# Transformer layer with normalised linear attention and Strassen gated feed-forward

A Trainium2 kernel in raw Bass for eight cores, and a series of changes to it. Each change is traced through the code, then its result is given.

Each core handles two sequences of 2048 tokens in 32 chunks of 128. The vector and scalar engines normalise each chunk and split it into two bf16 halves; the tensor engine forms key, value and query projections from these halves in PSUM banks. The attention result is added to the sum of the input and the normalised input, normalised again by the `y_` steps, and stored as seven operand blocks per 1024 tokens. A seven-product Strassen scheme then forms the gated hidden layer, and a second one forms the down projection. Every SBUF buffer has a hand-chosen address, many of them overlap, and beyond the order of each engine's own queue the ordering comes from the tokens that `Prog` turns into semaphore waits, kept in lists such as `npfree`, `nxfree` and `hrfree`.

## The kernel

This version passes the check below. Parts that the changes do not touch are left out, as marked.

~~~python
import numpy as np
import concourse.bass as bass
import concourse.mybir as mybir
from concourse.bass_utils import run_bass_kernel_spmd
F32 = mybir.dt.float32
BF16 = mybir.dt.bfloat16
I32 = mybir.dt.int32
AF = mybir.ActivationFunctionType
AX = mybir.AxisListType
OP = mybir.AluOpType
NCORES = 8
T = 2048
D = 1024
HID = 3072
NSEQ = 2
TOK = NSEQ * T
NCH = TOK // 128
CPS = T // 128
NDT = D // 128
NHC = HID // 128
NBLK = TOK // 512
NPAIR = NHC // 2
NSB = TOK // 1024
EPS = 1e-5
QS = 1.0 / 127.0
KB = 1024
SEQ = (3, 2, 6, 1, 5, 4, 7)
BANK = {3: "P", 2: "Q", 1: "R", 5: "P", 4: "Q", 7: "R", 6: "T"}
ASUM = {1: (11, 22, OP.add), 2: (21, 22, OP.add), 5: (11, 12, OP.add),
        6: (21, 11, OP.subtract), 7: (12, 22, OP.subtract)}
BSUM = {1: (11, 22, OP.add), 3: (12, 22, OP.subtract), 4: (21, 11, OP.subtract),
        6: (11, 12, OP.add), 7: (21, 22, OP.add)}
APLAIN = {3: 11, 4: 22}
BPLAIN = {2: 11, 5: 22}
APLACE = {1: 0, 2: 1, 5: 2, 6: 3, 7: 4, 3: 5, 4: 6}
BPLACE = {1: 0, 3: 1, 4: 2, 6: 3, 7: 4, 2: 5, 5: 6}
WBLOCK = {11: 5, 22: 6, 12: 7, 21: 8}
class Prog:
    ENGINES = ("sync", "gpsimd", "vector", "scalar", "tensor")
    SIGNAL = {"tensor": "te", "vector": "dv", "scalar": "ac", "gpsimd": "po"}
    def __init__(self, nc):
        self.nc = nc
        self.queue = {e: [] for e in self.ENGINES}
        self.count = {}
        self.handle = {}
        for name in self.SIGNAL.values():
            self._sem(name)
    def _sem(self, name):
        if name not in self.handle:
            self.handle[name] = self.nc.semaphore(name).__enter__()
            self.count[name] = 0
        return self.handle[name]
    def _bump(self, name, by):
        h = self._sem(name)
        self.count[name] += by
        return h, (name, self.count[name])
    def op(self, eng, fn, *after, signal=True):
        if not signal:
            self.queue[eng].append((_flat(after), fn, None, 0))
            return None
        h, tok = self._bump(self.SIGNAL[eng], 1)
        self.queue[eng].append((_flat(after), fn, h, 1))
        return tok
    def dma(self, eng, sem, out, in_, *after):
        h, tok = self._bump("d_" + sem, 16)
        self.queue[eng].append((_flat(after), lambda e: e.dma_start(out=out, in_=in_), h, 16))
        return tok
    def bump_dma(self, name):
        return self._bump("d_" + name, 16)
    def put(self, eng, fn, h, after):
        self.queue[eng].append((_flat(after), fn, h, 16))
# ... lines 72 to 100 left out
    def __init__(self, n):
        self.n = n
        self.free = [[] for _ in range(n)]
def build():
    nc = bass.Bass("TRN2", target_bir_lowering=False)
    def din(name, shape, dt=F32):
        return nc.dram_tensor(name, shape, dt, kind="ExternalInput").ap()
    def scratch(name, shape, dt):
        return nc.dram_tensor(name, shape, dt, kind="Internal").ap()
# ... lines 110 to 119 left out
    out_hbm = nc.dram_tensor("out", [TOK, D], F32, kind="ExternalOutput").ap()
# ... lines 121 to 129 left out
    arena = nc.alloc_sbuf_tensor("arena", [128, 207 * KB], mybir.dt.uint8)
    base = nc.lookup_mloc(arena).addr
    def A(name, shape, dt, kb):
        return nc.alloc_sbuf_tensor_at(name, shape, dt, offset=base + int(kb * KB)).ap()
    ident = A("ident_f", [128, 128], F32, 0)
# ... lines 135 to 162 left out
    nb = A("nb", [128, 4, 512], F32, 44.5)
    nsum = A("nsum", [128, 2, 512], F32, 116.5)
    npr_kept = A("npr", [128, 2, 2, 512], BF16, 120.5)
    npr_q = A("npr_q", [128, 2, 2, 512], BF16, 124.5)
    npr_f = A("npr_f", [128, 2, 2, 512], BF16, 192.5)
    wb = [A(f"wb{i}", [128, 9, 512], BF16, kb) for i, kb in enumerate((160.5, 169.5, 16.5))]
    wsl = [A(f"w{i}", [128, 2, NDT, D], BF16, 52.5 + 32 * i) for i in range(2)]
    stage = A("stage", [128, 2, D], F32, 116.5)
    acc = A("acc", [128, D], F32, 124.5)
    xt = A("xt", [128, 8, 2, NDT, 128], BF16, 128.5)
    x1 = A("x1", [128, 2, D], F32, 160.5)
    wkst = A("wkst", [128, NDT, D], F32, 84.5)
    t1 = A("t1", [128, D], F32, 168.5)
    hl1 = A("hl1", [128, 2, D], BF16, 172.5)
    bk_bc = A("bk_bc", [128, D], F32, 176.5)
    bv_bc = A("bv_bc", [128, D], F32, 180.5)
    m_bc = A("m_bc", [128, NSEQ, D], F32, 184.5)
    kl = A("kl", [128, 3, D], F32, 192.5)
    qs = A("qs", [128, 3, 512], F32, 192.5)
    nx = [A(f"nx{i}", [128, 4, 2, 4, 128], BF16, kb) for i, kb in
          enumerate((160.5, 168.5, 176.5, 184.5, 84.5, 92.5, 100.5, 66.5, 74.5, 128.5))]
    ring = [A(f"ring{i}", [128, 7, 4, 128], BF16, kb) for i, kb in enumerate((108.5, 198.5, 52.5, 59.5))]
    hf = A("hf", [128, 4, 512], F32, 136.5)
    ps = A("ps", [128, 2, 3, 512], F32, 144.5)
    gt = [A(f"gt{i}", [128, 512], F32, kb) for i, kb in enumerate((124.5, 126.5, 156.5, 158.5))]
    hb = A("hb", [128, 4, NPAIR, 128], F32, 16.5)
    hsum = [A(f"hsum{i}", [128, NPAIR, 128], F32, kb) for i, kb in enumerate((192.5, 160.5))]
    hring = [A(f"hr{i}", [128, NPAIR, 2, 128], BF16, kb)
             for i, kb in enumerate((8, 116.5, 128.5, 74.5, 198.5, 108.5, 66.5))]
    wdn = [A(f"wdn{i}", [128, NPAIR, 512], BF16, kb)
           for i, kb in enumerate((40.5, 168.5, 180.5, 84.5, 96.5, 52.5, 136.5))]
    h1 = [A(f"h1{i}", [128, D], F32, kb) for i, kb in enumerate((80.5, 124.5))]
    ost = [A(f"ost{i}", [128, 512], F32, kb) for i, kb in enumerate((134.5, 166.5, 156.5, 158.5))]
    def xbuf(i):
        return x0[:, i, :] if i < 2 else x1[:, i - 2, :]
    pb = [nc.alloc_psum_tensor(f"pb{i}", [128, 512], F32).ap() for i in range(8)]
    pbb = [pb[6 + v].bitcast(BF16) for v in range(2)]
    P = Prog(nc)
    pfree = [[] for _ in range(8)]
    turn = [0]
    def next_bank():
        i = turn[0] % 4
        turn[0] += 1
        return i
    def mm(out, lhsT, rhs, start, stop, *after, signal=False):
        return P.op("tensor", lambda e: e.matmul(out, lhsT, rhs, start=start, stop=stop,
                                                 skip_group_check=True), *after, signal=signal)
    def group(pairs, *after, bank=None, every=0, step=None):
        i = next_bank() if bank is None else bank
        tok = None
        for n, (lhsT, rhs) in enumerate(pairs):
# ... lines 214 to 219 left out
    def dve(fn, *after):
        return P.op("vector", fn, *after)
    def act(fn, *after):
        return P.op("scalar", fn, *after)
    def pool(fn, *after):
        return P.op("gpsimd", fn, *after)
    xs = Slots(4)
    xtok = {}
    def load_x(c, i):
        xtok[c] = P.dma("sync", f"x{i}", xbuf(i), x_in[c * 128:(c + 1) * 128, :], xs.free[i])
# ... lines 230 to 234 left out
    bfree = [[], []]
    def moments(src, dst, i, *after):
        a = dve(lambda e: e.bn_stats(out=bst[:, i, 0:6], in_=src[:, 0:512]), *after, bfree[i])
        b = dve(lambda e: e.bn_stats(out=bst[:, i, 6:12], in_=src[:, 512:1024]))
        g = dve(lambda e: e.bn_aggr(out=dst[:, 0:2],
                                    in_=bst[:, i, :].rearrange("p (g x) -> p g x", x=6)), a, b)
        bfree[i] = [g]
        return g
    def stats(c, i):
# ... lines 244 to 246 left out
        v = dve(lambda e: e.tensor_scalar(out=s[:, 3:4], in0=s[:, 1:2], scalar1=1.0 + EPS,
                                          scalar2=EPS * EPS, op0=OP.mult, op1=OP.add))
        r = act(lambda e: e.activation(out=s[:, 4:6], in_=s[:, 2:4], func=AF.Sqrt), v)
        q = dve(lambda e: e.reciprocal(out=s[:, 6:8], in_=s[:, 4:6]), r)
        n = dve(lambda e: e.tensor_scalar(out=s[:, 8:10], in0=s[:, 6:8], scalar1=s[:, 0:1],
# ... lines 252 to 254 left out
    tbuf = (t0, t1)
    hlbuf = (hl0, hl1)
    tfree = [[], []]
    hlfree = [[], []]
    def normal(src, scale, shift, j, *after):
        t, hl = tbuf[j], hlbuf[j]
        a = act(lambda e: e.activation(out=t, in_=src, func=AF.Identity, bias=shift, scale=scale),
                *after, tfree[j])
        b = act(lambda e: e.copy(hl[:, 0], t), a, hlfree[j])
        d = dve(lambda e: e.tensor_sub(out=hl[:, 1], in0=t, in1=hl[:, 0]), b, hlfree[j])
        tfree[j] = [d]
        return a, (b, d)
    def turned(j, ready, i, *after):
        hl = hlbuf[j]
        h, tok = P.bump_dma(f"tr{i}")
        P.put("sync", lambda e: e.dma_start_transpose(out=xt[:, i].rearrange("p v a b -> p (v a) b"),
                                                      in_=hl.rearrange("p v d -> p (v d)")),
              h, [ready, *after])
        hlfree[j] = [tok]
        return [tok]
    def turned_first(j, ready, i):
        hl = hlbuf[j]
        out = []
        for v in range(2):
            for k in range(NDT):
                tok = P.op("tensor", lambda e, v=v, k=k: e.transpose(
                    pbb[v][:, k * 128:(k + 1) * 128], hl[:, v, k * 128:(k + 1) * 128], identb),
                    *((ready[v], c_idb, pfree[6 + v]) if k == 0 else ()), signal=k == NDT - 1)
            m = act(lambda e, v=v: e.copy(xt[:, i, v].rearrange("p a b -> p (a b)"), pbb[v]), tok)
            pfree[6 + v] = [m]
            out.append(m)
        hlfree[j] = [tok]
        return out
    stg = Slots(2)
    nst = [0]
    accfree = []
    wfree = [[], []]
    def weight_pair(w, slot, k, buf, ld):
        hi = act(lambda e: e.activation(out=wsl[slot][:, 0, k, :], in_=buf, func=AF.Copy,
                                        scale=g_col[:, k:k + 1]), ld, c_g, wfree[slot])
        lo = dve(lambda e: e.scalar_tensor_tensor(out=wsl[slot][:, 1, k, :], in0=buf,
                                                  scalar=g_col[:, k:k + 1], in1=wsl[slot][:, 0, k, :],
                                                  op0=OP.mult, op1=OP.subtract), hi)
        wtok[w].append(lo)
    def weight_sum(w, k, buf, ld):
        if k == 0:
            a = dve(lambda e: e.tensor_scalar_mul(out=acc, in0=buf, scalar1=b_col[:, 0:1]),
                    ld, c_b, accfree)
        else:
            a = dve(lambda e: e.scalar_tensor_tensor(out=acc, in0=buf, scalar=b_col[:, k:k + 1],
                                                     in1=acc, op0=OP.mult, op1=OP.add),
                    ld, wsum[w])
        wsum[w] = a
    def weight_tile(w, slot, k):
        i = nst[0] % 2
        nst[0] += 1
        buf = stage[:, i, :]
        ld = P.dma("sync", f"stg{i}", buf, w_in[w][k], stg.free[i])
        weight_sum(w, k, buf, ld)
        weight_pair(w, slot, k, buf, ld)
        stg.free[i] = [wtok[w][-1]]
    wsum = {}
    wtok = {w: [] for w in "qkv"}
    def bias_row(w, dst, src, banks=(None, None)):
        nonlocal accfree
        ld = P.dma("sync", "brow" + w, dst, src.partition_broadcast(128))
        out = []
        for h in range(2):
            hs = slice(h * 512, (h + 1) * 512)
            i, tok = group([(ones, acc[:, hs])], c_ones, wsum[w], bank=banks[h])
            m = dve(lambda e, i=i, hs=hs: e.tensor_add(out=dst[:, hs], in0=dst[:, hs], in1=pb[i]),
                    tok, ld)
            pfree[i] = [m]
            out.append(m)
        accfree = [tok]
        return out
# ... lines 331 to 341 left out
    def project(w, slot, tile, h, *after, bank=None):
        hs = slice(h * 512, (h + 1) * 512)
        pairs = []
        for k in range(NDT):
            for a, b in ((0, 0), (0, 1), (1, 0)):
                pairs.append((tile[:, a, k, :], wsl[slot][:, b, k, hs]))
        return group(pairs, wtok[w][-1], *after, bank=bank)
# ... lines 349 to 353 left out
    NPIECE = 3 * NPAIR
    def piece_load(n):
        i = n % 3
        src = wgu_in[n // 2, n % 2] if n < 2 * NPAIR else wd_in[n - 2 * NPAIR]
        wbl[n] = P.dma("gpsimd", f"wb{i}", wb[i][:, 5:9, :].rearrange("p a b -> p (a b)"), src, wbs.free[i])
    def piece_sum(n):
        buf = wb[n % 3]
        sums, place = (ASUM, APLACE) if n < 2 * NPAIR else (BSUM, BPLACE)
        wbsum[n] = [dve(lambda e, m=m, a=a, b=b, op=op: e.tensor_tensor(
            out=buf[:, place[m], :], in0=buf[:, WBLOCK[a], :], in1=buf[:, WBLOCK[b], :], op=op),
            wbl[n], wbs.free[n % 3]) for m, (a, b, op) in sums.items()]
    def piece_store(n):
# ... lines 366 to 370 left out
        else:
            t = P.dma("sync", f"wbs{i}", s_wd[:, :, n - 2 * NPAIR, :].transpose([1, 0, 2]), wb[i][:, 0:7, :],
                      wbsum[n])
            wd_st[n - 2 * NPAIR] = t
        wbs.free[i] = [t]
    xts = Slots(8)
    xstore = {}
    xready = {}
    kls = Slots(3)
    klk = {}
    kstore = {}
    def load_k(c):
        i = c % 3
        klk[c] = P.dma("sync", f"kl{i}", kl[:, i, :], s_k[c * 128:(c + 1) * 128, :], kstore[c], kls.free[i])
    def load_xt(n, c):
        i = n % 8
        xready[c] = [P.dma("sync", f"xl{i}", xt[:, i].rearrange("p v a b -> p (v a b)"), s_xT[c],
                           xstore[c], xts.free[i])]
    sready = {}
    nready = {}
    kfree = [[], []]
    mready = {}
    mbc = {}
    mcols = {}
    kmtok = {}
    c_bk = None
    def prep_a(c):
        sready[c] = stats(c, c % 4)
    def prep_b(c):
        s = st[:, c, :]
        a, nready[c] = normal(xbuf(c % 4), s[:, 7:8], s[:, 9:10], c % 2, sready[c][0])
        xs.free[c % 4] = [a]
    def prep_c(c):
        i = c % 8
        xready[c] = turned(c % 2, nready[c], i, xts.free[i]) if c else turned_first(0, nready[c], i)
        xstore[c] = P.dma("gpsimd", f"xst{i}", s_xT[c],
                          xt[:, i].rearrange("p v a b -> p (v a b)"), xready[c])
    def max_columns(s):
        out = []
        for h in range(2):
            i = 6 + h
            for j in range(4):
                k = 4 * h + j
                tok = P.op("tensor", lambda e, i=i, j=j, k=k: e.transpose(
                    pb[i][:, j * 128:(j + 1) * 128], kmax[:, s, k * 128:(k + 1) * 128], ident),
                    *((kmtok[s], c_id, pfree[i]) if j == 0 else ()), signal=j == 3)
            m = dve(lambda e, i=i, h=h: e.tensor_reduce(
                out=mcol[:, s, 4 * h:4 * h + 4], in_=pb[i].rearrange("p (a b) -> p a b", b=128),
                axis=AX.X, op=OP.max), tok)
            pfree[i] = [m]
            out.append(m)
        mready[s] = tok
        mcols[s] = out
    def max_row(s):
        tr = P.op("tensor", lambda e: e.transpose(pb[6][0:NDT, 0:128], mcol[:, s, :], ident),
                  mcols[s], pfree[6])
        m = dve(lambda e: e.tensor_copy(out=mrow[:, s, :], in_=pb[6][0:NDT, 0:128]), tr)
        pfree[6] = [m]
        d = P.dma("sync", f"mst{s}", s_m[s].rearrange("(k p) -> k p", p=128), mrow[:, s, :], m)
        mbc[s] = P.dma("sync", f"mld{s}", m_bc[:, s, :], s_m[s].partition_broadcast(128), d)
    wkl = []
    for k in range(NDT):
        wkl.append(P.dma("sync", f"wk{k}", wkst[:, k, :], w_in["k"][k]))
        if k in (1, 3, 5):
            load_x(k // 2 + 1, k // 2 + 1)
    prep_a(0)
    c_idb = dve(lambda e: e.tensor_copy(out=identb, in_=ident), c_id)
    prep_b(0)
    for k in range(2):
        weight_pair("k", 0, k, wkst[:, k, :], wkl[k])
    prep_c(0)
    first = [next_bank(), next_bank()]
    for k in range(NDT):
        if k >= 2:
            weight_pair("k", 0, k, wkst[:, k, :], wkl[k])
        if k == 3:
            prep_a(1)
            prep_b(1)
        for h in range(2):
            for n, (a, b) in enumerate(((0, 0), (0, 1), (1, 0))):
                tok = mm(pb[first[h]], xt[:, 0, a, k, :], wsl[0][:, b, k, h * 512:(h + 1) * 512],
                         k == 0 and n == 0, k == NDT - 1 and n == 2,
                         *((wtok["k"][k], xready[0]) if n == 0 else ()),
                         signal=k == NDT - 1 and n == 2)
                if tok is not None:
                    first[h] = (first[h], tok)
# ... lines 457 to 459 left out
    for k in range(NDT):
        weight_sum("k", k, wkst[:, k, :], wkl[k])
    early = {0: first, 1: [project("k", 0, xt[:, 1], h, xready[1]) for h in range(2)]}
    prep_c(2)
    prep_a(3)
# ... lines 465 to 472 left out
    for c in range(NCH):
# ... lines 474 to 480 left out
        for h in range(2):
            hs = slice(h * 512, (h + 1) * 512)
            pi, tok = early[c][h] if c in early else project("k", 0, xt[:, i], h, xready[c])
            m = dve(lambda e, pi=pi, hs=hs, c=c: e.tensor_add(
                out=kst[:, c % 2, hs], in0=pb[pi], in1=bk_bc[:, hs]), tok, c_bk, kfree[c % 2])
            pfree[pi] = [m]
            ev.append(m)
            if h == 0 and 3 <= c and c + 1 < NCH:
                prep_c(c + 1)
        xts.free[i] = [tok, xstore[c]]
        klast = tok
        if c % CPS == 0:
            kmtok[s] = dve(lambda e, s=s, c=c: e.tensor_copy(out=kmax[:, s, :], in_=kst[:, c % 2, :]),
                           ev)
        else:
            kmtok[s] = dve(lambda e, s=s, c=c: e.tensor_max(
                out=kmax[:, s, :], in0=kmax[:, s, :], in1=kst[:, c % 2, :]), ev, kmtok[s])
        kstore[c] = P.dma("gpsimd", f"kst{c % 2}", s_k[c * 128:(c + 1) * 128, :], kst[:, c % 2, :], ev)
        kfree[c % 2] = [kstore[c], kmtok[s]]
        if 4 <= c < 4 + 2 * NDT and c % 2 == 0:
            weight_tile("v", 1, (c - 4) // 2)
        if c == 4 + 2 * NDT:
            c_bv = bias_row("v", bv_bc, bv_in)
        if c == CPS + 1:
            max_columns(0)
        if c == CPS + 2:
            max_row(0)
        if c == CPS + 6:
            z = dve(lambda e: e.memset(att, 0.0))
            z1 = dve(lambda e: e.memset(att[0:64, :, :, 128:129], 1.0), z)
            c_att = dve(lambda e: e.memset(att[64:128, :, :, 129:130], 1.0), z1)
        if c >= NCH - 4:
            load_xt(32 + c - NCH + 4, c - NCH + 4)
    load_k(0)
    load_k(1)
    wfree[0] = [klast]
    ekfree = [[kstore[NCH - 2], kstore[NCH - 1]], [kstore[NCH - 2], kstore[NCH - 1]]]
    vfree = [[], []]
    esfree = []
    estok = None
    ekready = {}
    vready = {}
    attready = {}
    def exps(c):
        nonlocal estok, esfree
        s, i, j = c // CPS, c % 3, c % 2
        a = dve(lambda e: e.tensor_sub(out=kl[:, i, :], in0=kl[:, i, :], in1=m_bc[:, s, :]),
                klk[c], mbc[s])
        b = act(lambda e: e.activation(out=ek[:, j, :], in_=kl[:, i, :], func=AF.Exp), a, ekfree[j])
        kls.free[i] = [b]
        if c % CPS == 0:
            estok = pool(lambda e: e.tensor_copy(out=esum, in_=ek[:, j, :]), b, esfree)
        else:
            estok = pool(lambda e: e.tensor_add(out=esum, in0=esum, in1=ek[:, j, :]), b, estok)
        ekready[c] = (b, estok)
# ... lines 536 to 559 left out
    def attend_done(s, last):
# ... lines 561 to 563 left out
        for n in range(2):
            for q in range(2):
# ... lines 566 to 571 left out
                out.append(m)
            pfree[b0 + n] = [out[-2], out[-1]]
        attready[s] = out
    exps(0)
    kend = [klast, kfree[0], kfree[1], tfree, hlfree, ev, xs.free]
    for i in range(3):
        wbs.free[i] = kend
    piece_load(0)
    c_bq = None
    for c in range(NCH):
# ... lines 582 to 584 left out
        if c + 2 < NCH:
            load_k(c + 2)
        ev = []
        for h in range(2):
            hs = slice(h * 512, (h + 1) * 512)
            pi, tok = project("v", 1, xt[:, i], h, xready[c])
            if c == 0 and h == 0:
                max_columns(1)
                vfree = [[mready[0], mready[1]], [mready[0], mready[1]]]
            if c == 0 and h == 1:
                max_row(1)
            m = dve(lambda e, pi=pi, hs=hs, c=c: e.tensor_add(
                out=vs[:, c % 2, hs], in0=pb[pi], in1=bv_bc[:, hs]), tok, c_bv, vfree[c % 2])
            pfree[pi] = [m]
            ev.append(m)
            if h == 0 and c > 0:
                attend(c - 1)
            if h == 0 and (c + 1) % CPS == 0:
                sums_done(c // CPS)
            if h == 0 and c + 1 < NCH:
                exps(c + 1)
        vready[c] = ev
        xts.free[i] = [tok]
        if c >= NCH - 4:
            load_xt(64 + c - NCH + 4, c - NCH + 4)
# ... lines 610 to 628 left out
    rbfree = []
    ytfree = []
    tyfree = []
    nbfree = []
    rbtok = {}
    yparts = {}
    yorder = [8 * b + 4 * h + j for b in range(NSB) for j in range(4) for h in range(2)]
    ystart = [attready[1], ekready[NCH - 1][1], vend, wbs.free]
    ysl = {c: n % 2 for n, c in enumerate(yorder)}
    nstore = {}
    nbtok = {}
    nsfree = [[ystart], [ystart]]
    npfree = [[ystart], [ystart], [ystart], [ystart]]
    nmade = {}
    yTfree = [[], []]
    yTtok = [None, None]
    nlow = {}
    nhigh = {}
    def y_fetch(c):
        i = 0
        extra = ystart if c in yorder[:2] else []
        xtok[c] = P.dma("sync", f"x{i}", x0[:, 0, :], x_in[c * 128:(c + 1) * 128, :], xs.free[0], extra)
        qcl[c] = P.dma("sync", f"qc{i}", qc[:, i], s_qT[:, :, c * 128:(c + 1) * 128].transpose([1, 0, 2]),
                       [qstore[(k, c // 4)] for k in range(NDT)], qcs.free[i], extra)
    def y_base(c):
        nonlocal rbfree
        i = 0
        rbtok[c] = act(lambda e: e.activation(out=rb, in_=x0[:, i, :], func=AF.Identity,
                                              bias=st[:, c, 8:9], scale=st[:, c, 10:11]),
                       xtok[c], sready[c], rbfree, ystart if c == yorder[0] else [])
        xs.free[i] = [rbtok[c]]
    def y_part(c, n):
        nonlocal ytfree
        s, i = c // CPS, 0
        b = 6 + n % 2
        heads = range(3 * n, min(3 * n + 3, NDT))
        m_ = len(heads)
        for j, p in enumerate(heads):
            tok = mm(pb[b][:, j * 130:(j + 1) * 130], qc[:, i, p, :], att[:, s, p, :], j == 0, True,
                     *((qcl[c], attready[s], pfree[b]) if j == 0 else ()), signal=j == m_ - 1)
        r = rq[:, n % 2, 0:2 * m_]
        src = pb[b][:, 0:130 * m_].rearrange("p (a b) -> p a b", b=130)
        a = dve(lambda e: e.reciprocal(out=r.rearrange("p (a b) -> p a b", b=2), in_=src[:, :, 128:130]), tok)
        m = dve(lambda e: e.tensor_tensor(
            out=yt[:, 384 * n:384 * n + 128 * m_].rearrange("p (a l) -> p a l", l=64),
            in0=src[:, :, 0:128].rearrange("p a (h l) -> p a h l", l=64),
            in1=r.rearrange("p (a b) -> p a b", b=2).unsqueeze(3).to_broadcast([128, m_, 2, 64]),
            op=OP.mult), a, ytfree)
        pfree[b] = [m]
        yparts.setdefault(c, []).append(m)
        if n == 2:
            qcs.free[i] = [tok]
    ytok = {}
    def y_sum(c):
        nonlocal ytfree
        m = pool(lambda e: e.tensor_add(out=rb, in0=rb, in1=yt), yparts[c], rbtok[c])
        ytfree = [m]
        ytok[c] = m
    def y_var(c):
        s = st3[:, c, :]
        g = moments(rb, s, ysl[c], ytok[c])
        ytok[c] = dve(lambda e: e.tensor_scalar_add(out=s[:, 2:3], in0=s[:, 1:2], scalar1=EPS), g)
    def y_root(c):
        s = st3[:, c, :]
        hstore[c] = P.dma("sync", "hst", s_h[c * 128:(c + 1) * 128, :], rb, ytok[c])
        ytok[c] = act(lambda e: e.activation(out=s[:, 3:4], in_=s[:, 2:3], func=AF.Sqrt), ytok[c])
    def y_scale(c):
        s = st3[:, c, :]
        q = dve(lambda e: e.reciprocal(out=s[:, 4:5], in_=s[:, 3:4]), ytok[c])
        ytok[c] = dve(lambda e: e.tensor_scalar(out=s[:, 5:6], in0=s[:, 4:5], scalar1=s[:, 0:1],
                                                scalar2=-1.0, op0=OP.mult, op1=OP.mult), q)
    def y_norm(c):
        nonlocal rbfree
        s = st3[:, c, :]
        a = act(lambda e: e.activation(out=ty, in_=rb, func=AF.Identity, bias=s[:, 5:6], scale=s[:, 4:5]),
                ytok[c], tyfree)
        ytok[c] = act(lambda e: e.copy(yhl[:, 0], ty), a, ytfree)
        rbfree = [a, hstore[c]]
    def y_low(c):
        nonlocal tyfree
        ytok[c] = dve(lambda e: e.tensor_sub(out=yhl[:, 1], in0=ty, in1=yhl[:, 0]), ytok[c], ytfree)
        tyfree = [ytok[c]]
# ... lines 711 to 728 left out
    def pair_buffer(b, n):
        if n % 4 < 2:
            return npr_kept[:, n % 4]
        return (npr_q if b == 0 else npr_f)[:, n % 4 - 2]
    def y_product(b, j, n):
        nonlocal nbfree
        if n > 2:
            k = n - 3
            if SEQ[k] in BSUM:
                nstore[(b, k, j)] = P.dma("sync", f"npr{k % 4}", s_n[b, k, j],
                                          pair_buffer(b, k).rearrange("p v t -> p (v t)"), nlow[k])
                npfree[k % 4] = [nstore[(b, k, j)]]
            else:
                half = BPLAIN[SEQ[k]] // 10 - 1
                nstore[(b, k, j)] = P.dma(
                    "sync", f"npl{half}", s_n[b, k, j].rearrange("p (v a t) -> p v a t", v=2, a=4),
                    yT[half][:, :, 4 * half:4 * half + 4, :], yTtok[half])
                yTfree[half].append(nstore[(b, k, j)])
        if 1 < n < 9 and SEQ[n - 2] in BSUM:
            k_ = n - 2
            whole, ready = nmade[k_]
            dst = pair_buffer(b, k_)
            nlow[k_] = dve(lambda e: e.tensor_sub(out=dst[:, 1, :], in0=whole, in1=dst[:, 0, :]),
                           nhigh[k_], ready, npfree[k_ % 4])
            nsfree[k_ % 2] = [nlow[k_], nhigh[k_]]
            nbfree = [nlow[k_], nhigh[k_]]
        if 0 < n < 8 and SEQ[n - 1] in BSUM:
            part, made = nmade[n - 1]
            top = pair_buffer(b, n - 1)
            nhigh[n - 1] = act(lambda e: e.copy(top[:, 0, :], part), made, npfree[(n - 1) % 4])
        if n < 7 and SEQ[n] in BSUM:
            x, y, op = BSUM[SEQ[n]]
            src = nsum[:, n % 2, :]
            ready = dve(lambda e: e.tensor_tensor(out=src, in0=nb[:, nblock[x], :], in1=nb[:, nblock[y], :],
                                                  op=op), list(nbtok.values()), nsfree[n % 2])
            nmade[n] = (src, ready)
    def y_steps(b):
        out = []
        sums = []
        for n, c in enumerate(yorder[8 * b:8 * b + 8]):
            g = 8 * b + n
            nxt = yorder[g + 1] if g + 1 < NCH else None
            def base(c=c):
                if c != yorder[0]:
                    y_base(c)
            def end(c=c, nxt=nxt):
                y_part(c, 2)
                if nxt is not None:
                    y_fetch(nxt)
            def nothing():
                pass
            chunk = [lambda c=c: y_part(c, 0), base, lambda c=c: y_part(c, 1), end, lambda c=c: y_sum(c),
                     nothing, nothing, lambda c=c: y_var(c), nothing, lambda c=c: y_root(c),
                     lambda c=c: y_scale(c), lambda c=c: y_norm(c), nothing, lambda c=c: y_low(c),
                     lambda c=c: y_turn(c), nothing, nothing, lambda c=c: y_blocks(c)]
            if sums:
                for f in chunk[:-1]:
                    out.append(f)
                    if sums:
                        out.append(sums.pop(0))
                out.append(chunk[-1])
            else:
                out += chunk
            if n % 2 == 1:
                sums = [lambda j=n // 2, m=m: y_product(b, j, m) for m in range(10)]
        for f in sums:
            out += [f, nothing]
        return out
    class Steps:
        def __init__(self, steps, calls):
            self.steps, self.calls, self.done, self.turn = steps, calls, 0, 0
        def __call__(self):
            self.turn += 1
            upto = min(len(self.steps), len(self.steps) * self.turn // self.calls)
            while self.done < upto:
                self.steps[self.done]()
                self.done += 1
    rfree = [[vend], [vend], [], []]
    rld = {}
    def load_ring(n):
        i = n % 4
        k = n % (2 * NPAIR)
        rld[n] = P.dma("sync", f"ring{i}", ring[i].rearrange("p m a b -> p (m a b)"), s_wgu[k // 2, k % 2],
                       wgu_st[k], rfree[i])
    nxfree = [[vend, wbs.free] for _ in range(7)] + [[], [], []]
    nxld = {}
    def load_nx(b, n):
        i = (7 * b + n) % 10
        nxld[(b, n)] = P.dma("sync", f"nx{i}", nx[i].rearrange("p j v a t -> p j (v a t)"),
                             s_n[b, n].transpose([1, 0, 2]), [nstore[(b, n, j)] for j in range(4)], nxfree[i])
    qfree = [[klast3] for _ in range(3)]
    nq = 0
    def load_q_block(b):
        for j in range(4):
            load_xt(64 + 4 * b + j, 4 * b + j)
# ... lines 824 to 862 left out
    psfree = [[qlast, qfree], [qlast, qfree]]
    def strassen(k, pairs_of, after_of, use12, use21, use11, use22, step):
        s3, s2, s1 = ps[:, k, 0, :], ps[:, k, 1, :], ps[:, k, 2, :]
        free = psfree[k]
        bank, tok, kept = {}, {}, {}
        for m in SEQ:
            r = BANK[m]
            first = r not in bank
            if first:
                bank[r] = bank6[0] % 6
                bank6[0] += 1
            i = bank[r]
            pairs = pairs_of(m)
            for n, (lhsT, rhs) in enumerate(pairs):
                last = n == len(pairs) - 1
                t = mm(pb[i], lhsT, rhs, first and n == 0, last,
                       *((after_of(m), pfree[i] if first else kept[r]) if n == 0 else ()), signal=last)
            tok[m] = t
            if m == 3:
                kept[r] = act(lambda e, i=i: e.copy(s3, pb[i]), t, free)
            elif m == 2:
                kept[r] = act(lambda e, i=i: e.copy(s2, pb[i]), t, free)
                diff = pool(lambda e: e.tensor_sub(out=s3, in0=s3, in1=s2), kept["P"], kept["Q"])
            elif m == 1:
                kept[r] = act(lambda e, i=i: e.copy(s1, pb[i]), t, free)
                both = pool(lambda e: e.tensor_add(out=s1, in0=s1, in1=s3), kept["R"], diff)
            elif m == 5:
                p_read = use12(i, t)
                c = dve(lambda e, i=bank["T"]: e.tensor_add(out=s1, in0=pb[i], in1=s1), tok[6], both)
                pfree[bank["T"]] = [c]
                u22 = use22(s1, c)
            elif m == 4:
                a = dve(lambda e, i=i: e.tensor_add(out=s2, in0=pb[i], in1=s3), t, diff)
                q_read = use21(i, [t, a])
                b = dve(lambda e, j=bank["P"]: e.tensor_sub(out=s2, in0=s2, in1=pb[j]), a, tok[5], p_read)
                pfree[bank["P"]] = [p_read, b]
                pfree[i] = [q_read, a]
            elif m == 7:
                c = dve(lambda e, i=i: e.tensor_add(out=s2, in0=pb[i], in1=s2), t, b)
                pfree[i] = [c]
                u11 = use11(s2, c)
            step(m, t)
        psfree[k] = [u11, u22, a, both]
    hblock = {11: 0, 12: 1, 21: 2, 22: 3}
    pending = []
    hffree = [[] for _ in range(4)]
    gtfree = [[qfree, npfree], [qfree, npfree], [qfree], [qfree]]
    npfree[2] = [npfree[2], qfree]
    npfree[3] = [npfree[3], qfree]
    gstore = {}
    lastmm = [None]
    def store_hidden(b, p, q, tok):
        gstore[(b, q)] = P.dma("sync", f"hf{q}", s_g[4 * b:4 * b + 4, q, :, p, :].transpose([1, 0, 2]),
                               hf[:, q, :].rearrange("p (j t) -> p j t", t=128), tok)
        hffree[q] = [gstore[(b, q)]]
    wdl = {}
    hbl = {}
    hbfree = [[] for _ in range(4)]
    hsfree = [[], []]
    hrfree = [[] for _ in range(7)]
    hready = {}
    hmade = {}
    NHS = 7 * (NCH // 2)
    hlast = {11: 4, 21: 2, 12: 6, 22: 6}
    def load_down(n, *after):
        wdl[n] = P.dma("sync", f"wdn{n}", wdn[n].rearrange("p a b -> p (a b)"),
                       s_wd[BPLACE[SEQ[n]]].rearrange("p a b -> p (a b)"), list(wd_st.values()), *after)
    def load_hb(j, x):
        q = hblock[x]
        hbl[(j, x)] = P.dma("sync", f"hb{q}", hb[:, q].rearrange("p a t -> p (a t)"),
                            s_g[j, q].rearrange("p a t -> p (a t)"), gstore[(j // 4, q)], hbfree[q])
    def hidden_total(n):
        j, k = divmod(n, 7)
        m = SEQ[k]
        if m in ASUM:
            x, y, op = ASUM[m]
            src = hsum[n % 2]
            ready = dve(lambda e: e.tensor_tensor(out=src, in0=hb[:, hblock[x]], in1=hb[:, hblock[y]], op=op),
                        hbl[(j, x)], hbl[(j, y)], hsfree[n % 2])
            used = (x, y)
        else:
            x = APLAIN[m]
            src = hb[:, hblock[x]]
            ready = hbl[(j, x)]
            used = (x,)
        hi = act(lambda e: e.copy(hring[n % 7][:, :, 0, :], src), ready, hrfree[n % 7])
        hmade[n] = (src, ready, hi, used)
    def hidden_rest(n):
        j, k = divmod(n, 7)
        src, ready, hi, used = hmade[n]
        lo = dve(lambda e: e.tensor_sub(out=hring[n % 7][:, :, 1, :], in0=src, in1=hring[n % 7][:, :, 0, :]),
                 hi, ready, hrfree[n % 7])
        hready[n] = lo
        if SEQ[k] in ASUM:
            hsfree[n % 2] = [lo]
        for x in hblock:
            if x in used:
                hbfree[hblock[x]] = [lo, ready, hi]
            if hlast[x] == k and j + 1 < NCH // 2:
                load_hb(j + 1, x)
    for b in range(NSB):
        fill = Steps(y_steps(b + 1), 153) if b + 1 < NSB else None
        if b == NSB - 1:
            yend = [nsfree, npfree, yTfree, nbfree, tyfree, ytfree, rbfree, qcs.free, xs.free]
            for q in range(4):
                hbfree[q] = yend
            for i, x in ((0, None), (1, None), (2, 9), (3, 8)):
                hrfree[i] = [yend, [] if x is None else nxfree[x]]
            hsfree = [[qfree], nxfree[0]]
            for x in hblock:
                load_hb(0, x)
            load_down(0, yend)
        for p in range(NPAIR):
            n = (b * NPAIR + p) * 2
            gtok = {}
            htok = {}
            def operands(n):
                return lambda m, b=b: [(ring[n % 4][:, APLACE[m], k, :], nx[(7 * b + SEQ.index(m)) % 10][:, :, v, k, :])
                                  for k in range(4) for v in range(2)]
            def silu(q, t, src, *after):
                gtok[q] = act(lambda e: e.activation(out=gt[q], in_=src, func=AF.Silu, scale=QS), t, gtfree[q],
                              *after)
                return gtok[q]
            def gated(q, t, src):
                htok[q] = dve(lambda e: e.scalar_tensor_tensor(
                    out=hf[:, q, :], in0=src, scalar=QS, in1=gt[q], op0=OP.mult, op1=OP.mult),
                    t, gtok[q], hffree[q])
                gtfree[q] = [htok[q]]
                return htok[q]
            def step(m, t):
                lastmm[0] = t
                while pending and m != 7:
                    pending.pop(0)()
                if fill:
                    fill()
                k = SEQ.index(m)
                if p == NPAIR - 1 and step.u == 1:
                    nxfree[(7 * b + k) % 10] = [t]
                    if 3 <= k + 3 < 7 and b + 1 < NSB:
                        load_nx(b + 1, k + 3)
                    if b == NSB - 1 and k in (1, 2, 4, 5):
                        load_down({1: 1, 2: 2, 4: 3, 5: 4}[k], nxfree[(7 * b + k - 1) % 10],
                                  nxfree[(7 * b + k) % 10])
                if p == NPAIR - 1 and step.u == 0 and k < 3 and b + 1 < NSB:
                    load_nx(b + 1, k)
                if b == NSB - 1 and step.u == 1 and p >= NPAIR - 5 and k in (2, 5):
                    n = p - (NPAIR - 5)
                    if n == 4:
                        hrfree[4] = rfree[1]
                    (hidden_total if k == 2 else hidden_rest)(n)
            for u, use in enumerate((silu, gated)):
                step.u = u
                strassen(u, operands(n + u), lambda m, n=n + u: (rld[n], nxld[(b, SEQ.index(m))]),
                         lambda i, t: use(2, t, pb[i]), lambda i, t: use(1, t, pb[i]),
                         lambda src, t: use(0, t, src), lambda src, t: use(3, t, src), step)
                rfree[(n + u) % 4] = [lastmm[0]]
                if n + u + 4 < 2 * NPAIR * NSB:
                    load_ring(n + u + 4)
            for q in (2, 3, 1, 0):
                pending.append(lambda b=b, p=p, q=q, tok=htok[q]: store_hidden(b, p, q, tok))
    while pending:
        pending.pop(0)()
    hend = [lastmm[0], hffree, gtfree, psfree]
    hrfree[5] = [rfree[0]]
    hrfree[6] = [nxfree[7]]
    h1free = [[hend, nxfree[8]], [hend]]
    h1ld = {}
    ofree = [hend, [hend, nxfree[0]], hend, hend]
    outs = []
    def load_h1(j):
        for h in range(2):
            c = 8 * (j // 4) + 4 * h + j % 4
            h1ld[(j, h)] = P.dma("sync", f"h1{h}", h1[h], s_h[c * 128:(c + 1) * 128, :], hstore[c], h1free[h])
    load_h1(0)
    hidden_total(5)
    def store_out(q, c, ws, m):
        o = P.dma("sync", f"out{q}", out_hbm[c * 128:(c + 1) * 128, ws], ost[q], m)
        ofree[q] = [o]
        outs.append(o)
    for j in range(NCH // 2):
        last = []
        def write(q, t, src, j=j):
            h, w = q // 2, q % 2
            c = 8 * (j // 4) + 4 * h + j % 4
            ws = slice(w * 512, (w + 1) * 512)
            m = dve(lambda e: e.scalar_tensor_tensor(out=ost[q], in0=src, scalar=QS, in1=h1[h][:, ws],
                                                     op0=OP.mult, op1=OP.add), t, h1ld[(j, h)], ofree[q])
            pending.append(lambda: store_out(q, c, ws, m))
            last.append(m)
            return m
        def step(m, t, j=j):
            n = 7 * j + SEQ.index(m)
            hrfree[n % 7] = [t]
            if n in (1, 2):
                load_down(n + 4, hend)
            while pending and m in (3, 4):
                pending.pop(0)()
            if n + 6 < NHS:
                hidden_total(n + 6)
            if n + 5 < NHS:
                hidden_rest(n + 5)
# ... lines 1064 to 1078 left out
_NC_CACHE = {}
def kernel(**inputs):
    def arr(name, dt=np.float32):
        return np.asarray(inputs[name], dtype=dt)
    x = np.ascontiguousarray(arr("L0_attn_x"))
    B = x.shape[0]
# ... lines 1085 to 1088 left out
    def cols(v):
        return np.ascontiguousarray(v.reshape(NDT, 128).T)
    def wt(name):
        return np.ascontiguousarray(arr(name).T).reshape(NDT, 128, D)
    def blocks(w):
        w = w.reshape(2, NPAIR, 128, 2, 4, 128).transpose(0, 3, 1, 5, 4, 2)
        return np.stack([w[0, 0], w[1, 1], w[0, 1], w[1, 0]], axis=2)
# ... lines 1096 to 1120 left out
~~~

## The check

Each version is built for the chip and then run in the instruction-level simulator with its race detector on. The run must end, and the outputs must be finite and agree with the reference within bounds. A version can fail by a data race (a PSUM bank conflict among them), a semaphore race, a deadlock, NaN or inf, wrong values, a read of memory that it has not written, or a refusal by the build. The simulator fills memory that was never written with NaN and refuses most reads of bytes that still belong to an earlier tile.

## Change 1, to the kernel above

~~~diff
--- before.py
+++ after.py
@@ -752,15 +752,20 @@
                            nhigh[k_], ready, npfree[k_ % 4])
             nsfree[k_ % 2] = [nlow[k_], nhigh[k_]]
             nbfree = [nlow[k_], nhigh[k_]]
-        if 0 < n < 8 and SEQ[n - 1] in BSUM:
+        if 0 < n < 8:
             part, made = nmade[n - 1]
             top = pair_buffer(b, n - 1)
             nhigh[n - 1] = act(lambda e: e.copy(top[:, 0, :], part), made, npfree[(n - 1) % 4])
-        if n < 7 and SEQ[n] in BSUM:
-            x, y, op = BSUM[SEQ[n]]
-            src = nsum[:, n % 2, :]
-            ready = dve(lambda e: e.tensor_tensor(out=src, in0=nb[:, nblock[x], :], in1=nb[:, nblock[y], :],
-                                                  op=op), list(nbtok.values()), nsfree[n % 2])
+        if n < 7:
+            m, i = SEQ[n], n % 2
+            ready = list(nbtok.values())
+            if m in BSUM:
+                x, y, op = BSUM[m]
+                src = nsum[:, i, :]
+                ready = dve(lambda e: e.tensor_tensor(out=src, in0=nb[:, nblock[x], :],
+                                                      in1=nb[:, nblock[y], :], op=op), ready, nsfree[i])
+            else:
+                src = nb[:, nblock[BPLAIN[m]], :]
             nmade[n] = (src, ready)
     def y_steps(b):
         out = []
~~~

The change lets `y_product` run its scalar-engine copy into `pair_buffer` for the `BPLAIN` blocks too, taking the source straight from `nb` where no sum is formed. Two things are to be checked: whether every `npr_kept` half is stored and free before a copy for a plain block writes it, and whether `nbfree` keeps `nb` unchanged until the added copies have read it.

`SEQ` puts the plain blocks at indices 1 and 4, and `pair_buffer` maps them to `npr_kept[:, 1]` and `npr_kept[:, 0]`. The copy for index 4 runs at `n == 5` and waits on `npfree[0]`, which index 0's store replaced at `n == 3`. The copy for index 1 runs at `n == 2` and waits on `npfree[1]`, set by index 5's store at `n == 8` of the previous pair, or on `ystart` the first time. The next writers, `nhigh[5]` and the following `nhigh[0]`, are later scalar copies of sums that wait on `nsfree`, whose `ac` counts come after the plain copies. Each half is therefore stored before a plain copy, and no store reads one.

The added copies wait on `list(nbtok.values())` before reading `nb`. At `n == 8` `nbfree` becomes `[nlow[6], nhigh[6]]`. Each scalar op adds 1 to `ac`, and `nhigh[1]` and `nhigh[4]` precede `nhigh[6]` there, so that count includes both. `wdn[0]` (40.5 to 52.5 KB) covers `nb` (44.5 to 52.5 KB), and `load_down(0, yend)` waits on `nbfree`. `hring[1]` (116.5 to 122.5 KB) covers `npr_kept[:, 0]`, and its `hrfree` entry holds `yend`, so it waits on `nbfree` too. `y_steps` puts the next chunk's `y_blocks` behind all ten `y_product` steps, so any later wait on `nbfree` follows the new reads.

Verdict: it passes the check.

Result: the version passed the check.

## Change 2, to the kernel above

~~~diff
--- before.py
+++ after.py
@@ -263,7 +263,7 @@
         b = act(lambda e: e.copy(hl[:, 0], t), a, hlfree[j])
         d = dve(lambda e: e.tensor_sub(out=hl[:, 1], in0=t, in1=hl[:, 0]), b, hlfree[j])
         tfree[j] = [d]
-        return a, (b, d)
+        return a, d
     def turned(j, ready, i, *after):
         hl = hlbuf[j]
         h, tok = P.bump_dma(f"tr{i}")
@@ -272,19 +272,6 @@
               h, [ready, *after])
         hlfree[j] = [tok]
         return [tok]
-    def turned_first(j, ready, i):
-        hl = hlbuf[j]
-        out = []
-        for v in range(2):
-            for k in range(NDT):
-                tok = P.op("tensor", lambda e, v=v, k=k: e.transpose(
-                    pbb[v][:, k * 128:(k + 1) * 128], hl[:, v, k * 128:(k + 1) * 128], identb),
-                    *((ready[v], c_idb, pfree[6 + v]) if k == 0 else ()), signal=k == NDT - 1)
-            m = act(lambda e, v=v: e.copy(xt[:, i, v].rearrange("p a b -> p (a b)"), pbb[v]), tok)
-            pfree[6 + v] = [m]
-            out.append(m)
-        hlfree[j] = [tok]
-        return out
     stg = Slots(2)
     nst = [0]
     accfree = []
@@ -391,7 +378,6 @@
     kfree = [[], []]
     mready = {}
     mbc = {}
-    mcols = {}
     kmtok = {}
     c_bk = None
     def prep_a(c):
@@ -402,13 +388,13 @@
         xs.free[c % 4] = [a]
     def prep_c(c):
         i = c % 8
-        xready[c] = turned(c % 2, nready[c], i, xts.free[i]) if c else turned_first(0, nready[c], i)
+        xready[c] = turned(c % 2, nready[c], i, xts.free[i])
         xstore[c] = P.dma("gpsimd", f"xst{i}", s_xT[c],
                           xt[:, i].rearrange("p v a b -> p (v a b)"), xready[c])
-    def max_columns(s):
+    def max_done(s):
         out = []
         for h in range(2):
-            i = 6 + h
+            i = next_bank()
             for j in range(4):
                 k = 4 * h + j
                 tok = P.op("tensor", lambda e, i=i, j=j, k=k: e.transpose(
@@ -419,15 +405,14 @@
                 axis=AX.X, op=OP.max), tok)
             pfree[i] = [m]
             out.append(m)
-        mready[s] = tok
-        mcols[s] = out
-    def max_row(s):
-        tr = P.op("tensor", lambda e: e.transpose(pb[6][0:NDT, 0:128], mcol[:, s, :], ident),
-                  mcols[s], pfree[6])
-        m = dve(lambda e: e.tensor_copy(out=mrow[:, s, :], in_=pb[6][0:NDT, 0:128]), tr)
-        pfree[6] = [m]
+        i = next_bank()
+        tr = P.op("tensor", lambda e, i=i: e.transpose(pb[i][0:NDT, 0:128], mcol[:, s, :], ident),
+                  out, pfree[i])
+        m = dve(lambda e, i=i: e.tensor_copy(out=mrow[:, s, :], in_=pb[i][0:NDT, 0:128]), tr)
+        pfree[i] = [m]
         d = P.dma("sync", f"mst{s}", s_m[s].rearrange("(k p) -> k p", p=128), mrow[:, s, :], m)
         mbc[s] = P.dma("sync", f"mld{s}", m_bc[:, s, :], s_m[s].partition_broadcast(128), d)
+        mready[s] = tok
     wkl = []
     for k in range(NDT):
         wkl.append(P.dma("sync", f"wk{k}", wkst[:, k, :], w_in["k"][k]))
@@ -443,7 +428,7 @@
     for k in range(NDT):
         if k >= 2:
             weight_pair("k", 0, k, wkst[:, k, :], wkl[k])
-        if k == 3:
+        if k == 4:
             prep_a(1)
             prep_b(1)
         for h in range(2):
@@ -502,9 +487,7 @@
         if c == 4 + 2 * NDT:
             c_bv = bias_row("v", bv_bc, bv_in)
         if c == CPS + 1:
-            max_columns(0)
-        if c == CPS + 2:
-            max_row(0)
+            max_done(0)
         if c == CPS + 6:
             z = dve(lambda e: e.memset(att, 0.0))
             z1 = dve(lambda e: e.memset(att[0:64, :, :, 128:129], 1.0), z)
@@ -513,9 +496,10 @@
             load_xt(32 + c - NCH + 4, c - NCH + 4)
     load_k(0)
     load_k(1)
+    max_done(1)
     wfree[0] = [klast]
     ekfree = [[kstore[NCH - 2], kstore[NCH - 1]], [kstore[NCH - 2], kstore[NCH - 1]]]
-    vfree = [[], []]
+    vfree = [[mready[0], mready[1]], [mready[0], mready[1]]]
     esfree = []
     estok = None
     ekready = {}
@@ -588,11 +572,6 @@
         for h in range(2):
             hs = slice(h * 512, (h + 1) * 512)
             pi, tok = project("v", 1, xt[:, i], h, xready[c])
-            if c == 0 and h == 0:
-                max_columns(1)
-                vfree = [[mready[0], mready[1]], [mready[0], mready[1]]]
-            if c == 0 and h == 1:
-                max_row(1)
             m = dve(lambda e, pi=pi, hs=hs, c=c: e.tensor_add(
                 out=vs[:, c % 2, hs], in0=pb[pi], in1=bv_bc[:, hs]), tok, c_bv, vfree[c % 2])
             pfree[pi] = [m]
@@ -652,14 +631,14 @@
                        [qstore[(k, c // 4)] for k in range(NDT)], qcs.free[i], extra)
     def y_base(c):
         nonlocal rbfree
-        i = 0
+        i = ysl[c]
         rbtok[c] = act(lambda e: e.activation(out=rb, in_=x0[:, i, :], func=AF.Identity,
                                               bias=st[:, c, 8:9], scale=st[:, c, 10:11]),
                        xtok[c], sready[c], rbfree, ystart if c == yorder[0] else [])
         xs.free[i] = [rbtok[c]]
     def y_part(c, n):
         nonlocal ytfree
-        s, i = c // CPS, 0
+        s, i = c // CPS, ysl[c]
         b = 6 + n % 2
         heads = range(3 * n, min(3 * n + 3, NDT))
         m_ = len(heads)
~~~

The change turns chunk 0 by DMA, merges `max_columns` and `max_row` into `max_done` on rotating banks, and indexes `y_base` and `y_part` by `ysl[c]`. Two things are to be checked: whether each bank `max_done` takes from `next_bank` has been evacuated and is released through `pfree`, and whether `y_base` and `y_part` read the `x0` and `qc` slots that `y_fetch` filled for that chunk.

`next_bank` rotates over banks 0 to 3, so the three takes in one `max_done` are distinct. In the key loop each projection up to `c == CPS + 1` has its `tensor_add` queued and recorded by `pfree[pi] = [m]` before `max_done(0)` runs there; `max_done(1)` runs after the whole loop. Its first transpose into each bank waits on `pfree[i]`, and the reduction or copy that empties the bank is put back by `pfree[i] = [m]`. The banks are in order.

`y_fetch` keeps `i = 0`: it writes `x0[:, 0, :]` and waits on `xs.free[0]`. `yorder` starts 0, 4, 1, so `ysl` gives slots 0, 1, 0. `y_base(4)` waits for chunk 4's load but reads `x0[:, 1, :]` and sets `xs.free[1]`. `y_fetch(1)` then waits on a `xs.free[0]` that names nothing of chunk 4. Its DMA writes the bytes that chunk 4's DMA may still be writing, with no wait between: a data race. `qc` slot 0 loses its wait likewise, but its load is queued after the `x` load. Chunk 4 would also use bytes of `x0[:, 1, :]` that `y_fetch` did not fill.

Verdict: it fails with a data race.

Result: the version failed with a data race.

~~~text
RaceCondition: Single-core race (core 0)
WRITE(x0_58) without proper synchronization with prior op WRITE(x0_58) that updates d_x0 to 160, but this WRITE only waited on d_x0 >= 144. Both are SDMA packets (numbered per (queue, engine) ring, over the whole run, in the order their producers registered them): prior is packets on HWDGE queue of SP (qSPDynamicHW) engines 0,1,2,3,4,5,6,7,8,9,10,11,12,13,14,15 (#213 on engine 0); current is packets on HWDGE queue of SP (qSPDynamicHW) engines 0,1,2,3,4,5,6,7,8,9,10,11,12,13,14,15 (#217 on engine 0): same ring (engine 0), but no packet from #213 up to (not including) #217 carries DMB or WB, and [cut]
[cut]
~~~

## Change 3, to the kernel above

~~~diff
--- before.py
+++ after.py
@@ -263,7 +263,7 @@
         b = act(lambda e: e.copy(hl[:, 0], t), a, hlfree[j])
         d = dve(lambda e: e.tensor_sub(out=hl[:, 1], in0=t, in1=hl[:, 0]), b, hlfree[j])
         tfree[j] = [d]
-        return a, (b, d)
+        return a, d
     def turned(j, ready, i, *after):
         hl = hlbuf[j]
         h, tok = P.bump_dma(f"tr{i}")
@@ -272,19 +272,6 @@
               h, [ready, *after])
         hlfree[j] = [tok]
         return [tok]
-    def turned_first(j, ready, i):
-        hl = hlbuf[j]
-        out = []
-        for v in range(2):
-            for k in range(NDT):
-                tok = P.op("tensor", lambda e, v=v, k=k: e.transpose(
-                    pbb[v][:, k * 128:(k + 1) * 128], hl[:, v, k * 128:(k + 1) * 128], identb),
-                    *((ready[v], c_idb, pfree[6 + v]) if k == 0 else ()), signal=k == NDT - 1)
-            m = act(lambda e, v=v: e.copy(xt[:, i, v].rearrange("p a b -> p (a b)"), pbb[v]), tok)
-            pfree[6 + v] = [m]
-            out.append(m)
-        hlfree[j] = [tok]
-        return out
     stg = Slots(2)
     nst = [0]
     accfree = []
@@ -391,7 +378,6 @@
     kfree = [[], []]
     mready = {}
     mbc = {}
-    mcols = {}
     kmtok = {}
     c_bk = None
     def prep_a(c):
@@ -402,13 +388,13 @@
         xs.free[c % 4] = [a]
     def prep_c(c):
         i = c % 8
-        xready[c] = turned(c % 2, nready[c], i, xts.free[i]) if c else turned_first(0, nready[c], i)
+        xready[c] = turned(c % 2, nready[c], i, xts.free[i])
         xstore[c] = P.dma("gpsimd", f"xst{i}", s_xT[c],
                           xt[:, i].rearrange("p v a b -> p (v a b)"), xready[c])
-    def max_columns(s):
+    def max_done(s):
         out = []
         for h in range(2):
-            i = 6 + h
+            i = next_bank()
             for j in range(4):
                 k = 4 * h + j
                 tok = P.op("tensor", lambda e, i=i, j=j, k=k: e.transpose(
@@ -419,15 +405,14 @@
                 axis=AX.X, op=OP.max), tok)
             pfree[i] = [m]
             out.append(m)
-        mready[s] = tok
-        mcols[s] = out
-    def max_row(s):
-        tr = P.op("tensor", lambda e: e.transpose(pb[6][0:NDT, 0:128], mcol[:, s, :], ident),
-                  mcols[s], pfree[6])
-        m = dve(lambda e: e.tensor_copy(out=mrow[:, s, :], in_=pb[6][0:NDT, 0:128]), tr)
-        pfree[6] = [m]
+        i = next_bank()
+        tr = P.op("tensor", lambda e, i=i: e.transpose(pb[i][0:NDT, 0:128], mcol[:, s, :], ident),
+                  out, pfree[i])
+        m = dve(lambda e, i=i: e.tensor_copy(out=mrow[:, s, :], in_=pb[i][0:NDT, 0:128]), tr)
+        pfree[i] = [m]
         d = P.dma("sync", f"mst{s}", s_m[s].rearrange("(k p) -> k p", p=128), mrow[:, s, :], m)
         mbc[s] = P.dma("sync", f"mld{s}", m_bc[:, s, :], s_m[s].partition_broadcast(128), d)
+        mready[s] = tok
     wkl = []
     for k in range(NDT):
         wkl.append(P.dma("sync", f"wk{k}", wkst[:, k, :], w_in["k"][k]))
@@ -443,7 +428,7 @@
     for k in range(NDT):
         if k >= 2:
             weight_pair("k", 0, k, wkst[:, k, :], wkl[k])
-        if k == 3:
+        if k == 4:
             prep_a(1)
             prep_b(1)
         for h in range(2):
@@ -502,9 +487,7 @@
         if c == 4 + 2 * NDT:
             c_bv = bias_row("v", bv_bc, bv_in)
         if c == CPS + 1:
-            max_columns(0)
-        if c == CPS + 2:
-            max_row(0)
+            max_done(0)
         if c == CPS + 6:
             z = dve(lambda e: e.memset(att, 0.0))
             z1 = dve(lambda e: e.memset(att[0:64, :, :, 128:129], 1.0), z)
@@ -513,9 +496,10 @@
             load_xt(32 + c - NCH + 4, c - NCH + 4)
     load_k(0)
     load_k(1)
+    max_done(1)
     wfree[0] = [klast]
     ekfree = [[kstore[NCH - 2], kstore[NCH - 1]], [kstore[NCH - 2], kstore[NCH - 1]]]
-    vfree = [[], []]
+    vfree = [[mready[0], mready[1]], [mready[0], mready[1]]]
     esfree = []
     estok = None
     ekready = {}
@@ -588,11 +572,6 @@
         for h in range(2):
             hs = slice(h * 512, (h + 1) * 512)
             pi, tok = project("v", 1, xt[:, i], h, xready[c])
-            if c == 0 and h == 0:
-                max_columns(1)
-                vfree = [[mready[0], mready[1]], [mready[0], mready[1]]]
-            if c == 0 and h == 1:
-                max_row(1)
             m = dve(lambda e, pi=pi, hs=hs, c=c: e.tensor_add(
                 out=vs[:, c % 2, hs], in0=pb[pi], in1=bv_bc[:, hs]), tok, c_bv, vfree[c % 2])
             pfree[pi] = [m]
~~~

The change turns chunk 0 by DMA transpose like the others, returns only `d` from `normal`, and merges the max steps into `max_done` on rotating banks. Two things are to be checked: whether waiting on `d` alone guarantees both halves of `hl` are written before `dma_start_transpose` reads them, and whether each bank `max_done` takes is free and correctly released through `pfree`.

In `normal`, `b` is the scalar copy that writes `hl[:, 0]`. The subtraction `d` lists `b` among its waits, because it reads `hl[:, 0]`, and it writes `hl[:, 1]`. The `dv` count of `d` is reached only when `d` has completed, and `d` cannot start until `b` has. `turned` puts `[ready, *after]` on the transpose, so it starts with both halves written. It leaves its own token in `hlfree[j]`, on which the next `b` and `d` wait, and chunk 0's matmuls wait on `xready[0]`. One token covers both halves.

`next_bank` cycles through banks 0 to 3, so the three takes of a `max_done` differ. Every key projection queued before `max_done(0)` at `c == CPS + 1` already has its `tensor_add` and `pfree[pi] = [m]`, and `max_done(1)` comes after the loop. The `j == 0` transposes wait on `kmtok[s]` and `pfree[i]`; the row transpose waits on `out`, both reductions, and `pfree[i]`. Each bank ends with `pfree[i] = [m]`, the vector op that read it. `mready[1]` also exists before `vfree` uses it.

Verdict: it passes the check.

Result: the version passed the check.

## Change 4, on top of change 3

~~~diff
--- before.py
+++ after.py
@@ -180,8 +180,8 @@
     kl = A("kl", [128, 3, D], F32, 192.5)
     qs = A("qs", [128, 3, 512], F32, 192.5)
     nx = [A(f"nx{i}", [128, 4, 2, 4, 128], BF16, kb) for i, kb in
-          enumerate((160.5, 168.5, 176.5, 184.5, 84.5, 92.5, 100.5, 66.5, 74.5, 128.5))]
-    ring = [A(f"ring{i}", [128, 7, 4, 128], BF16, kb) for i, kb in enumerate((108.5, 198.5, 52.5, 59.5))]
+          enumerate((160.5, 168.5, 176.5, 184.5, 98.5, 106.5, 198.5, 66.5, 74.5, 128.5))]
+    ring = [A(f"ring{i}", [128, 7, 4, 128], BF16, kb) for i, kb in enumerate((84.5, 91.5, 52.5, 59.5))]
     hf = A("hf", [128, 4, 512], F32, 136.5)
     ps = A("ps", [128, 2, 3, 512], F32, 144.5)
     gt = [A(f"gt{i}", [128, 512], F32, kb) for i, kb in enumerate((124.5, 126.5, 156.5, 158.5))]
@@ -190,7 +190,7 @@
     hring = [A(f"hr{i}", [128, NPAIR, 2, 128], BF16, kb)
              for i, kb in enumerate((8, 116.5, 128.5, 74.5, 198.5, 108.5, 66.5))]
     wdn = [A(f"wdn{i}", [128, NPAIR, 512], BF16, kb)
-           for i, kb in enumerate((40.5, 168.5, 180.5, 84.5, 96.5, 52.5, 136.5))]
+           for i, kb in enumerate((40.5, 84.5, 168.5, 180.5, 96.5, 52.5, 136.5))]
     h1 = [A(f"h1{i}", [128, D], F32, kb) for i, kb in enumerate((80.5, 124.5))]
     ost = [A(f"ost{i}", [128, 512], F32, kb) for i, kb in enumerate((134.5, 166.5, 156.5, 158.5))]
     def xbuf(i):
@@ -891,7 +891,7 @@
     gstore = {}
     lastmm = [None]
     def store_hidden(b, p, q, tok):
-        gstore[(b, q)] = P.dma("sync", f"hf{q}", s_g[4 * b:4 * b + 4, q, :, p, :].transpose([1, 0, 2]),
+        gstore[(b, q)] = P.dma("scalar", f"hf{q}", s_g[4 * b:4 * b + 4, q, :, p, :].transpose([1, 0, 2]),
                                hf[:, q, :].rearrange("p (j t) -> p j t", t=128), tok)
         hffree[q] = [gstore[(b, q)]]
     wdl = {}
@@ -948,10 +948,11 @@
             for i, x in ((0, None), (1, None), (2, 9), (3, 8)):
                 hrfree[i] = [yend, [] if x is None else nxfree[x]]
             hsfree = [[qfree], nxfree[0]]
-            for x in hblock:
-                load_hb(0, x)
-            load_down(0, yend)
         for p in range(NPAIR):
+            if b == NSB - 1 and p == 3:
+                for x in hblock:
+                    load_hb(0, x)
+                load_down(0, yend)
             n = (b * NPAIR + p) * 2
             gtok = {}
             htok = {}
@@ -970,7 +971,7 @@
                 return htok[q]
             def step(m, t):
                 lastmm[0] = t
-                while pending and m != 7:
+                while pending and m == 6:
                     pending.pop(0)()
                 if fill:
                     fill()
@@ -979,16 +980,18 @@
                     nxfree[(7 * b + k) % 10] = [t]
                     if 3 <= k + 3 < 7 and b + 1 < NSB:
                         load_nx(b + 1, k + 3)
-                    if b == NSB - 1 and k in (1, 2, 4, 5):
-                        load_down({1: 1, 2: 2, 4: 3, 5: 4}[k], nxfree[(7 * b + k - 1) % 10],
-                                  nxfree[(7 * b + k) % 10])
+                    if b == NSB - 1 and k in (1, 2, 4):
+                        load_down({1: 2, 2: 3, 4: 4}[k], nxfree[(7 * b + k - 1) % 10],
+                                  nxfree[(7 * b + k) % 10], rfree[1])
                 if p == NPAIR - 1 and step.u == 0 and k < 3 and b + 1 < NSB:
                     load_nx(b + 1, k)
-                if b == NSB - 1 and step.u == 1 and p >= NPAIR - 5 and k in (2, 5):
-                    n = p - (NPAIR - 5)
-                    if n == 4:
-                        hrfree[4] = rfree[1]
-                    (hidden_total if k == 2 else hidden_rest)(n)
+                if b == NSB - 1 and p == NPAIR - 1 and step.u == 0 and k == 0:
+                    load_down(1, rfree[0], rfree[1])
+                if b == NSB - 1 and step.u == 1 and NPAIR - 5 <= p < NPAIR - 1 and k in (2, 5):
+                    (hidden_total if k == 2 else hidden_rest)(p - (NPAIR - 5))
+                if b == NSB - 1 and step.u == 1 and p == NPAIR - 1 and k == 6:
+                    hrfree[4] = nxfree[6]
+                    hidden_total(4)
             for u, use in enumerate((silu, gated)):
                 step.u = u
                 strassen(u, operands(n + u), lambda m, n=n + u: (rld[n], nxld[(b, SEQ.index(m))]),
@@ -1002,7 +1005,7 @@
     while pending:
         pending.pop(0)()
     hend = [lastmm[0], hffree, gtfree, psfree]
-    hrfree[5] = [rfree[0]]
+    hrfree[5] = [nxfree[5]]
     hrfree[6] = [nxfree[7]]
     h1free = [[hend, nxfree[8]], [hend]]
     h1ld = {}
@@ -1013,6 +1016,7 @@
             c = 8 * (j // 4) + 4 * h + j % 4
             h1ld[(j, h)] = P.dma("sync", f"h1{h}", h1[h], s_h[c * 128:(c + 1) * 128, :], hstore[c], h1free[h])
     load_h1(0)
+    hidden_rest(4)
     hidden_total(5)
     def store_out(q, c, ws, m):
         o = P.dma("sync", f"out{q}", out_hbm[c * 128:(c + 1) * 128, ws], ost[q], m)
~~~

The change moves several `nx`, `ring` and `wdn` buffers, issues the `hf` stores from the scalar queue, and reschedules the last block's loads and `hidden_total(4)`. Two things are to be checked: whether the waits of each `load_down` cover every `ring` and `nx` buffer under its new address, and whether `hring[4]` and `hring[5]` are written only after the last matmul reads of `nx[6]` and `nx[5]`.

In the last block, `b == 3`, product index `k` reads `nx[1 + k]`, and the final pair's two passes use `ring[2]` and `ring[3]`. `wdn[1]` (84.5 to 96.5 KB) lies on `ring[0]` and `ring[1]`; its load waits on `rfree[0]` and `rfree[1]`, set after the previous pair's two passes, and no `load_ring` refills them because `n + u + 4` reaches 96. `wdn[2]` lies on `nx[1]` and `nx[2]`, `wdn[3]` on `nx[2]` and `nx[3]`. `wdn[4]` (96.5 to 108.5 KB) lies on the tail of `ring[1]`, `nx[4]` and part of `nx[5]`. Calls at `k` = 1, 2, 4 pass exactly those `nxfree` pairs plus `rfree[1]`. All are covered.

`hring[4]` (198.5 to 204.5 KB) lies inside `nx[6]`, last read at `k == 5` of the final pass, when `nxfree[6]` takes that product's token. At `k == 6` `hrfree[4] = nxfree[6]` precedes `hidden_total(4)`, and `hidden_rest(4)` follows. `hring[5]` (108.5 to 114.5 KB) lies inside `nx[5]`, last read at `k == 4`; `hrfree[5] = [nxfree[5]]` precedes `hidden_total(5)`. Both writes follow the last reads.

Verdict: it passes the check.

Result: the version passed the check.

## Change 5, on top of change 3

~~~diff
--- before.py
+++ after.py
@@ -180,8 +180,8 @@
     kl = A("kl", [128, 3, D], F32, 192.5)
     qs = A("qs", [128, 3, 512], F32, 192.5)
     nx = [A(f"nx{i}", [128, 4, 2, 4, 128], BF16, kb) for i, kb in
-          enumerate((160.5, 168.5, 176.5, 184.5, 84.5, 92.5, 100.5, 66.5, 74.5, 128.5))]
-    ring = [A(f"ring{i}", [128, 7, 4, 128], BF16, kb) for i, kb in enumerate((108.5, 198.5, 52.5, 59.5))]
+          enumerate((160.5, 168.5, 176.5, 184.5, 98.5, 106.5, 198.5, 66.5, 74.5, 128.5))]
+    ring = [A(f"ring{i}", [128, 7, 4, 128], BF16, kb) for i, kb in enumerate((84.5, 91.5, 52.5, 59.5))]
     hf = A("hf", [128, 4, 512], F32, 136.5)
     ps = A("ps", [128, 2, 3, 512], F32, 144.5)
     gt = [A(f"gt{i}", [128, 512], F32, kb) for i, kb in enumerate((124.5, 126.5, 156.5, 158.5))]
@@ -190,7 +190,7 @@
     hring = [A(f"hr{i}", [128, NPAIR, 2, 128], BF16, kb)
              for i, kb in enumerate((8, 116.5, 128.5, 74.5, 198.5, 108.5, 66.5))]
     wdn = [A(f"wdn{i}", [128, NPAIR, 512], BF16, kb)
-           for i, kb in enumerate((40.5, 168.5, 180.5, 84.5, 96.5, 52.5, 136.5))]
+           for i, kb in enumerate((40.5, 84.5, 168.5, 180.5, 96.5, 52.5, 136.5))]
     h1 = [A(f"h1{i}", [128, D], F32, kb) for i, kb in enumerate((80.5, 124.5))]
     ost = [A(f"ost{i}", [128, 512], F32, kb) for i, kb in enumerate((134.5, 166.5, 156.5, 158.5))]
     def xbuf(i):
@@ -891,7 +891,7 @@
     gstore = {}
     lastmm = [None]
     def store_hidden(b, p, q, tok):
-        gstore[(b, q)] = P.dma("sync", f"hf{q}", s_g[4 * b:4 * b + 4, q, :, p, :].transpose([1, 0, 2]),
+        gstore[(b, q)] = P.dma("scalar", f"hf{q}", s_g[4 * b:4 * b + 4, q, :, p, :].transpose([1, 0, 2]),
                                hf[:, q, :].rearrange("p (j t) -> p j t", t=128), tok)
         hffree[q] = [gstore[(b, q)]]
     wdl = {}
@@ -948,10 +948,11 @@
             for i, x in ((0, None), (1, None), (2, 9), (3, 8)):
                 hrfree[i] = [yend, [] if x is None else nxfree[x]]
             hsfree = [[qfree], nxfree[0]]
-            for x in hblock:
-                load_hb(0, x)
-            load_down(0, yend)
         for p in range(NPAIR):
+            if b == NSB - 1 and p == 3:
+                for x in hblock:
+                    load_hb(0, x)
+                load_down(0, yend)
             n = (b * NPAIR + p) * 2
             gtok = {}
             htok = {}
@@ -970,7 +971,7 @@
                 return htok[q]
             def step(m, t):
                 lastmm[0] = t
-                while pending and m != 7:
+                while pending and m == 6:
                     pending.pop(0)()
                 if fill:
                     fill()
~~~

The change moves several `nx`, `ring` and `wdn` buffers, issues the `hf` stores from the scalar queue at product 6, and delays the first `load_hb` and `load_down(0)`. Two things are to be checked: whether the existing `load_down` waits cover the buffers now under each `wdn`, and whether the `hrfree` entries hold `hring[4]` and `hring[5]` until `nx[6]` and `nx[5]` are last read.

`wdn[1]` now lies on `ring[0]` and `ring[1]`, `wdn[2]` on `nx[1]` and `nx[2]`, `wdn[3]` on `nx[2]` and `nx[3]`, `wdn[4]` on the tail of `ring[1]`, `nx[4]` and `nx[5]`. The calls at `k` = 1, 2, 4, 5 of the final pass wait on the tokens of that same product and the one before. The Trainium skill's TensorE page has matmuls complete in program order, and every read of those bytes is no later than the token. The existing waits cover the buffers.

`hring[4]` starts at 198.5 KB, now the start of `nx[6]`. At `p == 11`, `k == 2`, `hrfree[4] = rfree[1]` names the last matmul of the pair before, and `hidden_total(4)` queues its scalar copy into `hring[4]`. That copy can run once product 2 and its operands are done. `nx[6]` is read at `k == 5`, product 4, three products later; those matmuls wait on `kept["Q"]`, a scalar copy queued just before the `hring[4]` one. The write and the read are unordered, a race that can feed hidden values into product 4. `hring[5]` is held by the final `hf` stores' waits ahead of it on scalar.

Verdict: it fails with a data race.

Result: the version failed with a data race.

~~~text
RaceCondition: Single-core race (core 0)
READ(nx6_101) without proper synchronization with prior op WRITE(hr4_122) which is Activation instruction #1098, but this READ is only synchronized with Activation instructions through #1097.
Prior Instruction I-10839 : ACT TensorCopy out=[dt.bfloat16@hr4_122_set:[[3072, 128], [256, 12], [1, 128]]] in=[dt.float32@hsum0_116_set:[[1536, 128], [1, 1536]]]  update:S[ac]++1
Current Instruction I-22878 :  PE Matmult out=[dt.float32@pb3_set:[[512, 128], [1, 512]]] in=[dt.bfloat16@nx6_101_set:[[4096, 128], [1024, 4], [1, 128]], dt.bfloat16@ring3_108_set+3072:[[3584, 128], [1, 128]]] start_tensor_calc=False stop_tensor_calc=False tile_size=(128, 128) tile_position=(0, 0) 
~~~
